# Reordering the Vector and Scalar work between the two spectral layers: early kernel regrouping, the second variance chain and the mode update

A Trainium2 kernel in raw Bass, reviewed for correctness before it was run.

## The reference

~~~python
import numpy as np
import jax
import jax.numpy as jnp
def _softmax(x, axis=-1):
    return jax.nn.softmax(x, axis=axis)
def _gelu(x):
    return jax.nn.gelu(x, approximate=True)
def _silu(x):
    return jax.nn.silu(x)
def _sigmoid(x):
    return jax.nn.sigmoid(x)
def _layernorm(x, axis=-1, eps=1e-5):
    m = jnp.mean(x, axis=axis, keepdims=True)
    v = jnp.var(x, axis=axis, keepdims=True)
    return (x - m) / jnp.sqrt(v + eps)
def _scatter_add(tgt, idx, src, axis=0):
    return tgt.at[idx].add(src)
def _segment_sum(src, seg, n):
    return jax.ops.segment_sum(src, seg, n)
kernel_name = 'mk_conv_preact_d2_conv_nhwc64_e7ce08'
def setup_inputs(seed: int = 0):
    np.random.seed(seed)
    _w = jnp.asarray
    def _rec_inputs():
        import jax
        import jax.numpy as jnp
        _gk = jax.random.key(seed)
        x = -0.000125 + 0.9999 * jax.random.normal(jax.random.fold_in(_gk, 1), (8, 256, 256, 64), jnp.float32)
        return x
    x = _rec_inputs()
    def _L0_conv_setup():
        import jax, jax.numpy as jnp
        import numpy as np
        MODES = 12
        IN_C = 64
        OUT_C = 64
        key = jax.random.key(seed)
        k1, k2, k3 = jax.random.split(key, 3)
        x = jax.random.normal(k1, (8, 256, 256, IN_C), dtype=jnp.float32)
        w_real = jax.random.normal(k2, (IN_C, OUT_C, MODES, MODES), dtype=jnp.float32) * 0.01
        w_imag = jax.random.normal(k3, (IN_C, OUT_C, MODES, MODES), dtype=jnp.float32) * 0.01
        return {'x': x, 'w_real': w_real, 'w_imag': w_imag}
    _L0_conv_all = _L0_conv_setup()
    _L0_conv_in = {k: v for k, v in _L0_conv_all.items() if k in ('w_real', 'w_imag', )}
    del _L0_conv_all
    def _L1_conv_setup():
        import jax, jax.numpy as jnp
        import numpy as np
        M0F, M0B, M1 = (16, 16, 17)
        key = jax.random.key(seed)
        k1, k2, k3 = jax.random.split(key, 3)
        X = jax.random.normal(k1, (16, 128, 128, 64), dtype=jnp.float32)
        kernel_re = jax.random.uniform(k2, (32, 17, 64, 64), dtype=jnp.float32)
        kernel_im = jax.random.uniform(k3, (32, 17, 64, 64), dtype=jnp.float32)
        return {'X': X, 'kernel_re': kernel_re, 'kernel_im': kernel_im}
    _L1_conv_all = _L1_conv_setup()
    _L1_conv_in = {k: v for k, v in _L1_conv_all.items() if k in ('kernel_re', 'kernel_im', )}
    del _L1_conv_all
    return {
        "x": x,
        "L0_conv_w_real": _L0_conv_in["w_real"],
        "L0_conv_w_imag": _L0_conv_in["w_imag"],
        "L1_conv_kernel_re": _L1_conv_in["kernel_re"],
        "L1_conv_kernel_im": _L1_conv_in["kernel_im"],
    }
def reference(x, L0_conv_w_real, L0_conv_w_imag, L1_conv_kernel_re, L1_conv_kernel_im):
    import jax
    import jax.numpy as jnp
    def _L0_conv_ref(x, w_real, w_imag):
        import jax, jax.numpy as jnp
        import numpy as np
        MODES = 12
        IN_C = 64
        OUT_C = 64
        xc = jnp.transpose(x, (0, 3, 1, 2)).astype(jnp.complex64)
        x_ft = jnp.fft.fft2(xc, axes=(-2, -1))
        x_ft = x_ft[:, :, :MODES, :MODES]
        w = w_real + 1j * w_imag
        out_ft = jnp.einsum('bcmn,comn->bomn', x_ft, w)
        B = x.shape[0]
        H, W = (x.shape[1], x.shape[2])
        out_full = jnp.zeros((B, OUT_C, H, W), dtype=jnp.complex64)
        out_full = out_full.at[:, :, :MODES, :MODES].set(out_ft)
        out = jnp.fft.ifft2(out_full, axes=(-2, -1))
        return jnp.transpose(jnp.real(out), (0, 2, 3, 1))
    def _L1_conv_ref(X, kernel_re, kernel_im):
        import jax, jax.numpy as jnp
        import numpy as np
        M0F, M0B, M1 = (16, 16, 17)
        kernel = kernel_re + 1j * kernel_im
        Co = kernel.shape[-2]
        s1, s2 = (X.shape[-3], X.shape[-2])
        Xf = jnp.fft.rfftn(X, axes=(-3, -2), norm='forward')
        Yf = jnp.zeros(Xf.shape[:-1] + (Co,), dtype=Xf.dtype)
        Yf = Yf.at[:, :M0F, :M1].set(jnp.einsum('xyij,bxyj->bxyi', kernel[:M0F, :M1], Xf[:, :M0F, :M1]))
        Yf = Yf.at[:, -M0B:, :M1].set(jnp.einsum('xyij,bxyj->bxyi', kernel[-M0B:, :M1], Xf[:, -M0B:, :M1]))
        return jnp.fft.irfftn(Yf, axes=(-3, -2), s=(s1, s2), norm='forward')
    def _gn(v, G=32, eps=1e-5):
        B_, H_, W_, C_ = v.shape
        g = v.reshape(B_, H_, W_, G, C_ // G)
        m = jnp.mean(g, axis=(1, 2, 4), keepdims=True)
        s = jnp.var(g, axis=(1, 2, 4), keepdims=True)
        return ((g - m) / jnp.sqrt(s + eps)).reshape(v.shape)
    def _ln_c(v, eps=1e-6):
        m = jnp.mean(v, axis=-1, keepdims=True)
        s = jnp.var(v, axis=-1, keepdims=True)
        return (v - m) / jnp.sqrt(s + eps)
    def _ln_t(v, eps=1e-5):
        m = jnp.mean(v, axis=-1, keepdims=True)
        s = jnp.var(v, axis=-1, keepdims=True)
        return (v - m) / jnp.sqrt(s + eps)
    def _to_tokens(v):
        B_, H_, W_, C_ = v.shape
        return v.reshape(B_, H_ * W_, C_)
    def _from_tokens(t, like):
        return t.reshape(like.shape)
    x = x + _L0_conv_ref(_gn(x), L0_conv_w_real, L0_conv_w_imag)
    x = x + _L1_conv_ref(_gn(x), L1_conv_kernel_re, L1_conv_kernel_im)
    return x
_drawn_inputs = setup_inputs
def setup_inputs(seed=0):
    import zlib
    import numpy as np
    out = dict(_drawn_inputs(seed))
    spreads = {}
    factors = {'L0_conv_w_real': 4.281, 'L0_conv_w_imag': 4.268}
    for name, (base, spread) in spreads.items():
        noise = np.random.default_rng([zlib.crc32(name.encode()), seed]).standard_normal(out[name].shape)
        drawn = base * np.exp(spread * noise) if base else spread * noise
        out[name] = jnp.asarray(drawn.astype(out[name].dtype))
    for name, factor in factors.items():
        out[name] = (out[name] * factor).astype(out[name].dtype)
    return out
~~~

## The kernel before

This version passed the check below.

Parts that the change does not touch are left out, as marked.

~~~python
from contextlib import ExitStack
import numpy as np
import concourse.bass as bass
from concourse import mybir
F32 = mybir.dt.float32
F32R = mybir.dt.float32r
ALU = mybir.AluOpType
ACT = mybir.ActivationFunctionType
AX = mybir.AxisListType
B, H, W, C = 8, 256, 256, 64
P = 128
HT = H // P
WF, WH = 2, W // 2
M0 = 12
MR, NR = 17, 17
MX = 2 * (MR - 1)
MODES = MX * NR
NPIX = H * W
G = C // 2
EPS = 1e-5
SLOTS = 8
WS = WH // SLOTS
SLOT = HT * WF * WS * C
WT = 8
TILES = WH // WT
HB = 2 * MR
NE, NO = NR // 2 + 1, NR // 2
CG = 4
GROUPS = C // CG
BANK = 512
CHUNK = 16
CHUNKS = MODES // CHUNK
KG = CHUNK // 4
WIDE = 4
QG = 8
QGROUPS = -(-HB // QG)
PIECES = SLOTS // 2
PW = 2 * WS
ZG = BANK // (WF * PW)
ZGROUPS = C // ZG
FT = SLOTS * HT * WF * 2
PT = FT // PIECES
ZBANKS = (2, 3, 0, 1)
LOW = 64
def columns(names_widths):
    at, out = 0, {}
    for name, width in names_widths:
        out[name] = (at, width)
        at += width
    return out, at
EARLY, EARLY_W = columns([("rows", HT * WF * 2 * HB), ("even", 2 * NE), ("odd", 2 * NO), ("turn", P), ("flip", P),
                          ("flipturn", P), ("minus_j", P), ("place_re", P), ("place_im", P), ("place_conj", P),
                          ("pair", P), ("pair_top", P), ("spread", P), ("ones", 1), ("eps", 1), ("minus_n_top", 1),
                          ("two_top", 1)])
STEPS = ["group_sums", "mean0", "meansq_x", "mean0_sq", "var0", "inv0", "dc0", "staged0", "staged0_dc", "y0_a",
         "y0_b", "yh", "yh_dc", "cross", "cross_yh", "add_dc", "quad", "dquad", "add_modes", "seed_n0", "seed",
         "mean1", "var1_part", "mean1_sq", "var1", "inv1", "inv1n", "add_n0", "add_conj", "dc1"]
AFTER = {name: i + 1 for i, name in enumerate(STEPS)}
LATE, LATE_W = columns([("ident", P)])
BACK, BACK_W = columns([("rows_high", HT * P), ("rows_low", HT * P), ("cols_high", W), ("cols_low", W)])
def rounded(a):
    bits = np.asarray(a, np.float32).view(np.uint32).astype(np.uint64)
    return ((bits + 0x7FF + ((bits >> 12) & 1)) & 0xFFFFF000).astype(np.uint32).view(np.float32).astype(np.float64)
def constants():
    early, late = np.zeros((P, EARLY_W)), np.zeros((P, LATE_W))
    def put(t, where, name, value, row=0):
        a, w = where[name]
        value = value.reshape(value.shape[0], -1)
        t[row:row + value.shape[0], a:a + value.shape[1]] = value
    m, n, h = np.arange(MR), np.arange(NR), np.arange(H)
    angle = 2 * np.pi * ((h[:, None] * m[None, :]) % H) / H
    basis = np.stack([np.cos(angle), np.sin(angle)], -1)
    rows = np.zeros((P, HT, WF, 2, MR, 2))
    for ht in range(HT):
        for wf in range(WF):
            for odd in range(2):
                rows[:, ht, wf, odd] = basis[ht * P:(ht + 1) * P] * (-1 if wf and odd else 1)
    put(early, EARLY, "rows", rows)
    put(early, EARLY, "even", basis[:WH, 0::2].transpose(0, 2, 1))
    put(early, EARLY, "odd", basis[:WH, 1::2].transpose(0, 2, 1))
    eye, none = np.eye(C), np.zeros((C, C))
    blocks = {"turn": [[none, -eye], [eye, none]], "flip": [[eye, none], [none, -eye]],
              "flipturn": [[none, eye], [eye, none]], "minus_j": [[none, eye], [-eye, none]]}
    for name, b in blocks.items():
        put(early, EARLY, name, np.block(b).T)
    put(early, EARLY, "place_re", np.hstack([0.5 * eye, none]))
    put(early, EARLY, "place_im", np.hstack([none, 0.5 * eye]))
# ... lines 88 to 91 left out
    put(early, EARLY, "spread", np.tile(np.kron(np.eye(G), np.ones((1, 2))), (1, 2)) / (2 * NPIX))
    put(early, EARLY, "ones", np.ones((P, 1)))
    put(early, EARLY, "eps", np.full((P, 1), EPS))
    top = np.repeat([1.0, 0.0], C)[:, None]
    put(early, EARLY, "minus_n_top", -NPIX * top)
# ... lines 97 to 107 left out
def spectral_layers(nc, x, w_re, w_im, k_re, k_im, early_c, late_c, back_c, out):
    ctx = ExitStack()
    with ctx:
        def sem(name):
            return ctx.enter_context(nc.semaphore(name))
# ... lines 113 to 129 left out
        banks = ctx.enter_context(nc.psum_tensor("banks", [P, 8, BANK], F32))
        def const(name, rows=P):
            t, where = (early, EARLY) if name in EARLY else (late, LATE)
            a, w = where[name]
# ... lines 134 to 138 left out
        xpos = ring[:, :].rearrange("p (hf pos g two) -> p hf g pos two", hf=2, g=G, two=2)
        xmv = xm[:, :].rearrange("p (m n b) -> p m n b", n=NR, b=B)
        def part(a, w, rows=P):
            return arena[0:rows, a:a + w], a + w
# ... lines 143 to 157 left out
        sumsqv = sumsq.rearrange("p (b g) -> p b g", b=B)
        L0 = M0 * M0
        w0, at0 = part(0, C * L0)
        xs0, at0x = part(at0, L0 * 2 * B)
        y0, at1 = part(at0x, L0 * 2 * B, C)
        yh, at1 = part(at1, L0 * B)
        tmp, at1 = part(at1, L0 * B)
        w0v = w0.rearrange("p (o f) -> p o f", f=L0)
        xs0v = xs0.rearrange("p (m n v b) -> p m n v b", m=M0, n=M0, v=2)
        xs0f = xs0.rearrange("p (f v b) -> p f v b", v=2, b=B)
        y0v = y0.rearrange("p (m n vb) -> p m n vb", m=M0, n=M0)
        y0f = y0.rearrange("p (f v b) -> p f v b", v=2, b=B)
        res, atr = part(0, MODES * 2 * B, C)
# ... lines 171 to 177 left out
        assert at3 <= arena.shape[1]
        rawv = raw.rearrange("p (k g ri e j) -> p k g ri e j", k=2, g=KG, ri=2, e=2)
        raw2v = raw2.rearrange("p (k g e rj) -> p k g e rj", k=2, g=KG, e=2)
        ktv = kt.rearrange("p (k f i) -> p k f i", k=2, f=CHUNK)
        xstv = xst.rearrange("p (k f v b) -> p k f v b", k=2, f=CHUNK, v=2)
# ... lines 183 to 189 left out
        def vec(i, rows=P):
            return small[0:rows, i * B:(i + 1) * B]
        gsum, mean0, mean0_sq, var0, std0, inv0, dc0, quad, dquad = (vec(i) for i in range(9))
        mean1, mean1_sq, var1, std1, inv1, inv1n, meansq_x = (vec(i) for i in range(9, 16))
        row_basis_loaded, consts_loaded, back_loaded = sem("row_basis_loaded"), sem("consts_loaded"), sem("back_loaded")
        pads_cleared = sem("pads_cleared")
# ... lines 196 to 201 left out
        w0_loaded = sem("w0_loaded")
        pe_mix, act_mix, dve_mix = sem("pe_mix"), sem("act_mix"), sem("dve_mix")
        y0_done, y0_stored = sem("y0_done"), sem("y0_stored")
        res_cleared = sem("res_cleared")
        k_loaded = [sem(f"k_loaded{i}") for i in range(2)]
        regrouped_act, regrouped_dve = sem("regrouped_act"), sem("regrouped_dve")
        kt_done, kt_act, kt_dve = sem("kt_done"), sem("kt_act"), sem("kt_dve")
        staged, turned_done, turned_stored = sem("staged"), sem("turned_done"), sem("turned_stored")
        mixed, summed = sem("mixed"), sem("summed")
# ... lines 211 to 221 left out
        def _(sp):
# ... lines 223 to 246 left out
            def load_k(k, i):
                for ri in range(2):
                    src = k_dram[ri][k] if isinstance(k, int) else \
                        k_dram[ri][bass.ds(k, 1)].rearrange("k p g ej -> p (k g) ej")
                    sp.dma_start(rawv[:, i, :, ri].rearrange("p g e j -> p g (e j)"), src).then_inc(k_loaded[i], 16)
            sp.wait_ge(y0_done, 5)
            load_k(0, 0)
            load_k(1, 1)
            with sp.Fori(1, CHUNKS // 2) as kk:
                for i in range(2):
                    sp.wait_ge(regrouped_act, (kk - 1) * 2 + i + 1)
                    sp.wait_ge(regrouped_dve, (kk - 1) * 2 + i + 1)
                    load_k(2 * kk + i, i)
            def write_out(b, s, k):
# ... lines 261 to 275 left out
            with sp.Fori(1, B - 1) as k:
                image(k, k - 1, True)
            image(B - 1, B - 2, False)
            for s in range(SLOTS):
                sp.wait_ge(stored[s], B * 32)
        @block.tensor
        def _(pe):
            row_basis = const("rows").rearrange("p (ht wf k) -> p ht wf k", ht=HT, wf=WF)
            def row_product(b, t, i):
                ht, wf = i // WF, i % WF
# ... lines 286 to 294 left out
            def turn_group(b, g, first):
# ... lines 296 to 303 left out
                for j in range(CG):
                    last = nc.tensor.transpose(banks[:, 4 + g % 2, j * 2 * HB:(j + 1) * 2 * HB],
                                               rows_f[:, g * CG + j, :], const("ident")[0:2 * HB, 0:2 * HB])
                last.then_inc(turned, 1)
            def column_mode(b, i, first, wide=False):
                if i == 0:
                    pe.wait_ge(turn_stored, b * GROUPS + GROUPS)
# ... lines 311 to 320 left out
            def complex_modes(b):
                pe.wait_ge(cols_stored, b * 2 + 2)
                for minus, mats in ((0, ("ident", "turn")), (1, ("flip", "flipturn"))):
                    for q in range(2):
                        src = cols_fv[:, q, 16:0:-1, :] if minus else cols_fv[:, q, 0:16, :]
                        last = nc.tensor.matmul(banks[:, 4 + minus, 0:MODES // 2], const(mats[q]), src,
                                                start=(q == 0), stop=(q == 1))
                    last.then_inc(modes_done, 1)
# ... lines 329 to 349 left out
            with pe.Fori(2, B) as b:
                forward(b, False)
            for g in range(GROUPS):
                turn_group(B - 1, g, False)
            for i in range(2 * MR):
                column_mode(B - 1, i, False, wide=True)
            complex_modes(B - 1)
            pe.wait_ge(sumsq_done, B)
            pe.wait_ge(cols_stored, 2 * B)
            for b in range(B):
                last = nc.tensor.matmul(banks[0:G, 6, b:b + 1], sumsqv[:, b, :], const("ones"), start=True, stop=True)
            last.then_inc(pe_mix, 1)
            pe.wait_ge(modes_stored, 2 * B)
            nc.tensor.matmul(banks[:, 7, 0:B], const("pair_top"), xm[:, 0:B], start=True, stop=True)
            pe.wait_ge(dve_mix, AFTER["group_sums"])
            nc.tensor.matmul(banks[:, 7, B:2 * B], const("spread", G), gsum[0:G], start=True, stop=True
                             ).then_inc(pe_mix, 1)
            pe.wait_ge(dve_mix, AFTER["staged0_dc"])
            for t in range(3):
                nc.tensor.matmul(banks[:, t, 0:48 * B], const("minus_j"), xs0f[:, t * 48:(t + 1) * 48, 0, :],
                                 start=True, stop=True).then_inc(pe_mix, 1)
            pe.wait_ge(w0_loaded, 64)
            for t in range(5):
                f0, f1 = t * 32, min(t * 32 + 32, L0)
                pe.wait_ge(act_mix, 2 + (f1 - 1) // 48)
                for f in reversed(range(f0, f1)):
                    a = max(f0, f - WIDE + 1)
# ... lines 377 to 379 left out
            pe.wait_ge(y0_stored, 3)
            pe.wait_ge(dve_mix, AFTER["y0_b"])
            for t in range(3):
                for v, name in enumerate(("place_re", "place_im")):
                    nc.tensor.matmul(banks[:, t, 0:48 * B], const(name, C), y0f[:, t * 48:(t + 1) * 48, v, :],
                                     start=(v == 0), stop=(v == 1))
            for v, name in enumerate(("place_re", "place_conj")):
                last = nc.tensor.matmul(banks[:, 3, 0:(M0 - 1) * B], const(name, C),
                                        y0v[:, M0 - 1:0:-1, 0, v * B:(v + 1) * B], start=(v == 0), stop=(v == 1))
            last.then_inc(pe_mix, 1)
            pe.wait_ge(dve_mix, AFTER["dquad"])
            nc.tensor.matmul(banks[:, 4, 0:B], const("pair_top"), xm[:, 0:B], start=True, stop=True)
            nc.tensor.matmul(banks[:, 4, B:2 * B], const("pair"), dquad, start=True, stop=True).then_inc(pe_mix, 1)
            def prepare(k, i, reused):
                pe.wait_ge(regrouped_act, k + 1)
                pe.wait_ge(regrouped_dve, k + 1)
                if reused:
                    pe.wait_ge(kt_act, k - 1)
                    pe.wait_ge(kt_dve, k - 1)
                for e in range(2):
                    for g in range(KG):
                        last = nc.tensor.transpose(banks[:, 2 * i + e, g * P:(g + 1) * P], raw2v[:, i, g, e, :],
                                                   const("ident"))
                    last.then_inc(kt_done, 1)
                pe.wait_ge(staged, k + 1)
                if reused:
                    pe.wait_ge(turned_stored, k - 1)
                nc.tensor.matmul(banks[:, 4 + i, 0:CHUNK * B], const("minus_j"), xstv[:, i, :, 0, :],
                                 start=True, stop=True).then_inc(turned_done, 1)
            def mix(k, i, reused):
                pe.wait_ge(kt_act, k + 1)
                pe.wait_ge(kt_dve, k + 1)
                pe.wait_ge(turned_stored, k + 1)
                if reused:
                    pe.wait_ge(summed, k - 1)
                for f in reversed(range(CHUNK)):
# ... lines 416 to 418 left out
                last.then_inc(mixed, 1)
            prepare(0, 0, False)
            prepare(1, 1, False)
            mix(0, 0, False)
            prepare(2, 0, True)
            mix(1, 1, False)
            with pe.Fori(1, CHUNKS // 2 - 1) as kk:
                prepare(2 * kk + 1, 1, True)
# ... lines 427 to 431 left out
            mix(CHUNKS - 1, 1, True)
            def turn_basis(k, j, first=False):
                if j == 0:
                    pe.wait_ge(tb_ready, k + 1)
                if j >= 4:
                    pe.wait_ge(q_low, k * QGROUPS + j - 3)
                a = j * QG * 2 * NR
                last = nc.tensor.matmul(banks[:, j % 4, 0:C], early[0:C, a:a + P], const("ident")[0:C, 0:C],
                                        start=True, stop=True)
                for c in range(1, min(QG, HB - j * QG)):
                    last = nc.tensor.transpose(banks[0:2 * NR, j % 4, c * C:(c + 1) * C], tbf[:, j * QG + c, :],
                                               const("ident")[0:C, 0:C])
                last.then_inc(q_done, 1)
            def columns_group(k, n, first=False):
                j, zg = n // ZGROUPS, n % ZGROUPS
                if n == 0:
# ... lines 448 to 459 left out
                last.then_inc(z_done, 1)
            def rows_tile(k, t, first=False):
                j, s, ht, wf, wh = t // PT, t // 8, t // 4 % 2, t // 2 % 2, t % 2
                if t % PT == 0:
# ... lines 464 to 491 left out
            with pe.Fori(1, B - 1) as k:
                inverse(k, False, True)
            inverse(B - 1, False, False)
        @block.scalar
        def _(act):
            def store_rows(b, t, reused):
                act.wait_ge(rows_done, b * TILES + t + 1)
                if reused and t == 0:
                    act.wait_ge(turned, b * GROUPS)
                nc.scalar.copy(rows_f[:, :, t * WT:(t + 1) * WT].rearrange("k c w -> k w c"),
                               banks[0:2 * HB, t % 4, :].rearrange("k (w c) -> k w c", c=C)).then_inc(rows_stored, 1)
            def store_turned(b, g, reused):
                act.wait_ge(turned, b * GROUPS + g + 1)
                if reused and g == 0:
                    act.wait_ge(cols_done, b)
                nc.scalar.copy(rows_tv[:, :, g * CG:(g + 1) * CG].rearrange("w k c -> w c k"),
                               banks[:, 4 + g % 2, 0:CG * 2 * HB].rearrange("w (c k) -> w c k", c=CG)
                               ).then_inc(turn_stored, 1)
            def store_columns(b, reused):
                act.wait_ge(cols_done, b + 1)
                if reused:
                    act.wait_ge(modes_done, 2 * b)
                for odd, n in ((0, NE), (1, NO)):
                    nc.scalar.copy(cols_fv[:, :, :, odd::2].rearrange("p q m n -> p m q n"),
                                   banks[:, 6 + odd, 0:MR * 2 * n].rearrange("p (m q n) -> p m q n", m=MR, q=2)
                                   ).then_inc(cols_stored, 1)
            def store_modes(b):
                act.wait_ge(modes_done, 2 * b + 2)
                for minus in range(2):
                    dst = xm[:, :].rearrange("p (f b) -> p f b", b=B)[:, minus * MODES // 2:(minus + 1) * MODES // 2,
# ... lines 522 to 524 left out
            for t in range(TILES):
                store_rows(0, t, False)
            act.wait_ge(back_loaded, 16)
            nc.scalar.copy(back[:, :], back_raw).then_inc(split_ready, 1)
            def forward(b, first):
                for g in range(GROUPS):
                    store_turned(b - 1, g, not first)
                for t in range(11):
                    store_rows(b, t, True)
                store_columns(b - 1, not first)
                for t in range(11, 13):
                    store_rows(b, t, True)
                store_modes(b - 1)
                for t in range(13, TILES):
                    store_rows(b, t, True)
            forward(1, True)
            with act.Fori(2, B) as b:
                forward(b, False)
            for g in range(GROUPS):
                store_turned(B - 1, g, True)
            store_columns(B - 1, True)
            store_modes(B - 1)
            act.wait_ge(dve_mix, AFTER["var0"])
            nc.scalar.activation(std0, var0, ACT.Sqrt, bias=const("eps")).then_inc(act_mix, 1)
            for t in range(3):
                act.wait_ge(pe_mix, 3 + t)
                nc.scalar.copy(xs0f[:, t * 48:(t + 1) * 48, 1, :],
                               banks[:, t, 0:48 * B].rearrange("p (f b) -> p f b", b=B)).then_inc(act_mix, 1)
            for t, n in ((0, 32), (2, 32), (4, 16)):
                act.wait_ge(y0_done, t + 1)
                nc.scalar.copy(y0[:, t * BANK:t * BANK + n * 2 * B], banks[0:C, 3 + t, 0:n * 2 * B]
                               ).then_inc(y0_stored, 1)
            act.wait_ge(dve_mix, AFTER["var1"])
            nc.scalar.activation(std1, var1, ACT.Sqrt, bias=const("eps")).then_inc(act_mix, 1)
            def regroup(k, i, loads, reused):
                act.wait_ge(k_loaded[i], loads * 32)
                if reused:
                    act.wait_ge(kt_done, 2 * k - 2)
                nc.scalar.copy(raw2v[:, i, :, :, 0:C], rawv[:, i, :, 0]).then_inc(regrouped_act, 1)
            def prepare(k, i, reused):
                act.wait_ge(kt_done, 2 * k + 1)
                if reused:
                    act.wait_ge(mixed, k - 1)
                nc.scalar.copy(ktv[:, i, :, 0::2], banks[:, 2 * i, :].rearrange("p (f i) -> p f i", f=CHUNK)
                               ).then_inc(kt_act, 1)
                act.wait_ge(turned_done, k + 1)
                nc.scalar.copy(xstv[:, i, :, 1, :], banks[:, 4 + i, 0:CHUNK * B].rearrange("p (f b) -> p f b", b=B)
                               ).then_inc(turned_stored, 1)
            act.wait_ge(pe_mix, 6)
            act.wait_ge(dve_mix, AFTER["seed"])
            regroup(0, 0, 1, False)
            regroup(1, 1, 1, False)
            prepare(0, 0, False)
            regroup(2, 0, 2, True)
            prepare(1, 1, False)
            with act.Fori(1, CHUNKS // 2 - 1) as kk:
                regroup(2 * kk + 1, 1, kk + 1, True)
                prepare(2 * kk, 0, True)
                regroup(2 * kk + 2, 0, kk + 2, True)
                prepare(2 * kk + 1, 1, True)
            regroup(CHUNKS - 1, 1, CHUNKS // 2, True)
            prepare(CHUNKS - 2, 0, True)
            prepare(CHUNKS - 1, 1, True)
            def turned_high(k, j):
                n = min(QG, HB - j * QG)
                act.wait_ge(q_done, k * QGROUPS + j + 1)
                nc.scalar.copy(qsv[0:2 * NR, :, j * QG:j * QG + n].rearrange("nb o k -> nb k o"),
                               banks[0:2 * NR, j % 4, 0:n * C].rearrange("nb (k o) -> nb k o", o=C)
                               ).then_inc(q_high, 1)
            def columns_high(k, n):
                j, zg = n // ZGROUPS, n % ZGROUPS
                act.wait_ge(z_done, k * PIECES * ZGROUPS + n + 1)
                nc.scalar.copy(zg_view[0:HB, j % 2, zg * ZG:(zg + 1) * ZG, :],
                               banks[0:HB, ZBANKS[n % 4], :].rearrange("p (o x) -> p o x", o=ZG)).then_inc(z_high, 1)
            def inverse(k, more):
                for n in range(ZGROUPS, PIECES * ZGROUPS):
                    columns_high(k, n)
                if more:
                    for j in range(QGROUPS):
                        turned_high(k + 1, j)
                    for n in range(ZGROUPS):
                        columns_high(k + 1, n)
            act.wait_ge(pads_cleared, 1)
            for j in range(QGROUPS):
                turned_high(0, j)
            act.wait_ge(pads_cleared, 2)
            for n in range(ZGROUPS):
                columns_high(0, n)
            act.wait_ge(pads_cleared, 3)
            inverse(0, True)
            with act.Fori(1, B - 1) as k:
                inverse(k, True)
            inverse(B - 1, False)
        @block.gpsimd
        def _(pool):
# ... lines 620 to 627 left out
        @block.vector
        def _(dve):
            def statistics(b):
                for hf in range(2):
                    for s in range(4 * hf, 4 * hf + 4):
                        dve.wait_ge(x_loaded[s], b * 32 + 32)
                    for g in range(G):
                        last = nc.vector.bn_stats(bnv[:, hf, g, :], xpos[:, hf, g])
                    last.then_inc(stats_done, TILES // 2)
                dve.wait_ge(stats_done, b * TILES + TILES)
                nc.vector.tensor_tensor(sqa.rearrange("p (x y) -> p x y", y=2), bns[:, :, :, 1], bns[:, :, :, 1],
                                        ALU.mult).then_inc(stat_step, 1)
                dve.wait_ge(stat_step, 2 * b + 1)
                nc.vector.scalar_tensor_tensor(sqb.rearrange("p (x y) -> p x y", y=2),
                                               sqa.rearrange("p (x y) -> p x y", y=2), float(SLOTS // 2 * SLOT // C),
                                               bns[:, :, :, 2], ALU.mult, ALU.add).then_inc(stat_step, 1)
                dve.wait_ge(stat_step, 2 * b + 2)
                nc.vector.tensor_reduce(sumsqv[:, bass.ds(b, 1), :].rearrange("p b g -> p (b g)"),
                                        sqb.rearrange("p (hf g eo) -> p g hf eo", hf=2, g=G), AX.XY,
                                        ALU.add).then_inc(sumsq_done, 1)
            with dve.Fori(0, B) as b:
                statistics(b)
            done = [0]
            def step(name, ins):
                done[0] += 1
                assert AFTER[name] == done[0]
                ins.then_inc(dve_mix, 1)
            def after(name):
                dve.wait_ge(dve_mix, AFTER[name])
            v = nc.vector
            dve.wait_ge(pe_mix, 1)
            step("group_sums", v.tensor_copy(gsum[0:G], banks[0:G, 6, 0:B]))
            dve.wait_ge(pe_mix, 2)
            step("mean0", v.tensor_copy(mean0, banks[:, 7, 0:B]))
            step("meansq_x", v.tensor_copy(meansq_x, banks[:, 7, B:2 * B]))
            after("meansq_x")
            step("mean0_sq", v.tensor_tensor(mean0_sq, mean0, mean0, ALU.mult))
            after("mean0_sq")
            step("var0", v.tensor_tensor(var0, meansq_x, mean0_sq, ALU.subtract))
            dve.wait_ge(act_mix, 1)
            step("inv0", v.reciprocal(inv0, std0))
            dve.wait_ge(modes_stored, 2 * B)
            step("dc0", v.scalar_tensor_tensor(dc0, mean0, const("minus_n_top"), xm[:, 0:B], ALU.mult, ALU.add))
            after("dc0")
            step("staged0", v.tensor_tensor(xs0v[:, :, :, 0, :], xmv[:, 0:M0, 0:M0, :],
                                            inv0.rearrange("p (m n b) -> p m n b", m=1, n=1
                                                           ).broadcast_to([P, M0, M0, B]), ALU.mult))
            after("staged0")
            step("staged0_dc", v.tensor_tensor(xs0[:, 0:B], dc0, inv0, ALU.mult))
            for t, name in ((1, "y0_a"), (3, "y0_b")):
                dve.wait_ge(y0_done, t + 1)
                step(name, v.tensor_copy(y0[:, t * BANK:(t + 1) * BANK], banks[0:C, 3 + t, :]))
            dve.wait_ge(pe_mix, 6)
            step("yh", v.tensor_copy(yh.rearrange("p (t f) -> p t f", t=3), banks[:, 0:3, 0:48 * B]))
            after("yh")
            step("yh_dc", v.tensor_scalar(yh[:, 0:B], banks[:, 0, 0:B], const("two_top"), None, ALU.mult))
            after("yh_dc")
            xsel = xmv[:, 0:M0, 0:M0, :].rearrange("p m n b -> p m (n b)")
            yhm = yh.rearrange("p (m nb) -> p m nb", m=M0)
            step("cross", v.scalar_tensor_tensor(tmp.rearrange("p (m nb) -> p m nb", m=M0), xsel, 2.0, yhm,
                                                 ALU.mult, ALU.add))
            after("cross")
            step("cross_yh", v.tensor_tensor(tmp, tmp, yh, ALU.mult))
            step("add_dc", v.tensor_tensor(xm[:, 0:B], xm[:, 0:B], yh[:, 0:B], ALU.add))
            after("add_dc")
            step("quad", v.tensor_reduce(quad, tmp.rearrange("p (f b) -> p b f", b=B), AX.X, ALU.add))
            after("quad")
            step("dquad", v.scalar_tensor_tensor(dquad, quad, 2.0, tmp[:, 0:B], ALU.mult, ALU.subtract))
            step("add_modes", v.tensor_tensor(xmv[:, 0:M0, 1:M0, :], xmv[:, 0:M0, 1:M0, :],
                                              yhm[:, :, B:].rearrange("p m (n b) -> p m n b", b=B), ALU.add))
            dve.wait_ge(y0_stored, 3)
            dve.wait_ge(res_cleared, 1)
            resm = res.rearrange("p (m n vb) -> p m n vb", m=MX, n=NR)
            step("seed_n0", v.tensor_scalar(resm[:, 0:M0, 0, :], y0v[:, :, 0, :], 1.0 / NPIX, None, ALU.mult))
            step("seed", v.tensor_scalar(resm[:, 0:M0, 1:M0, :], y0v[:, :, 1:M0, :], 0.5 / NPIX, None, ALU.mult))
            dve.wait_ge(pe_mix, 7)
            step("mean1", v.tensor_copy(mean1, banks[:, 4, 0:B]))
            step("var1_part", v.scalar_tensor_tensor(inv1, banks[:, 4, B:2 * B], 1.0 / NPIX, meansq_x, ALU.mult,
                                                     ALU.add))
            after("var1_part")
            step("mean1_sq", v.tensor_tensor(mean1_sq, mean1, mean1, ALU.mult))
            after("mean1_sq")
            step("var1", v.tensor_tensor(var1, inv1, mean1_sq, ALU.subtract))
            dve.wait_ge(act_mix, 5)
            step("inv1", v.reciprocal(inv1, std1))
            after("inv1")
            step("inv1n", v.tensor_scalar(inv1n, inv1, 1.0 / NPIX, None, ALU.mult))
            step("add_n0", v.tensor_tensor(xmv[:, 1:M0, 0, :], xmv[:, 1:M0, 0, :], yhm[:, 1:, 0:B], ALU.add))
            step("add_conj", v.tensor_tensor(xmv[:, MX - M0 + 1:MX, 0, :], xmv[:, MX - M0 + 1:MX, 0, :],
                                             banks[:, 3, 0:(M0 - 1) * B].rearrange("p (m b) -> p m b", b=B), ALU.add))
            step("dc1", v.scalar_tensor_tensor(xm[:, 0:B], mean1, const("minus_n_top"), xm[:, 0:B], ALU.mult,
                                               ALU.add))
            after("dc1")
            xf = xm[:, :].rearrange("p (f b) -> p f b", b=B)
            def regroup(k, i, loads, reused):
                dve.wait_ge(k_loaded[i], loads * 32)
                if reused:
                    dve.wait_ge(kt_done, 2 * k - 2)
                v.tensor_copy(raw2v[:, i, :, :, C:2 * C], rawv[:, i, :, 1]).then_inc(regrouped_dve, 1)
            def stage(k, i, reused):
                if reused:
                    dve.wait_ge(mixed, k - 1)
                v.tensor_tensor(xstv[:, i, :, 0, :], xf[:, bass.ds(k * CHUNK, CHUNK), :],
                                inv1n.rearrange("p (f b) -> p f b", f=1).broadcast_to([P, CHUNK, B]), ALU.mult
                                ).then_inc(staged, 1)
            def store_kernels(k, i):
                dve.wait_ge(kt_done, 2 * k + 2)
                v.tensor_copy(ktv[:, i, :, 1::2], banks[:, 2 * i + 1, :].rearrange("p (f i) -> p f i", f=CHUNK)
                              ).then_inc(kt_dve, 1)
            def add_up(k, i):
                dve.wait_ge(mixed, k + 1)
                dst = resf[:, bass.ds(k * CHUNK, CHUNK), :]
                v.tensor_tensor(dst, dst, banks[0:C, 6 + i, 0:CHUNK * 2 * B].rearrange("p (f vb) -> p f vb", f=CHUNK),
                                ALU.add).then_inc(summed, 1)
            regroup(0, 0, 1, False)
            regroup(1, 1, 1, False)
            stage(0, 0, False)
            store_kernels(0, 0)
            stage(1, 1, False)
            regroup(2, 0, 2, True)
            store_kernels(1, 1)
            stage(2, 0, True)
            add_up(0, 0)
            regroup(3, 1, 2, True)
            store_kernels(2, 0)
            with dve.Fori(1, CHUNKS // 2 - 1) as kk:
                stage(2 * kk + 1, 1, True)
                add_up(2 * kk - 1, 1)
                regroup(2 * kk + 2, 0, kk + 2, True)
                store_kernels(2 * kk + 1, 1)
                stage(2 * kk + 2, 0, True)
                add_up(2 * kk, 0)
                regroup(2 * kk + 3, 1, kk + 2, True)
                store_kernels(2 * kk + 2, 0)
            stage(CHUNKS - 1, 1, True)
            add_up(CHUNKS - 3, 1)
            store_kernels(CHUNKS - 1, 1)
            add_up(CHUNKS - 2, 0)
            add_up(CHUNKS - 1, 1)
            dve.wait_ge(summed, CHUNKS)
            v.memset(tb[:, 0, 1], 0.0).then_inc(tb_cleared, 1)
            dve.wait_ge(tb_cleared, 1)
            def bases(k, b):
                plus = resv[:, 1:MR - 1, :, :, bass.ds(b, 1)].rearrange("o m n v b -> o m v (n b)")
                minus = resv[:, MR:MX, :, :, bass.ds(b, 1)].rearrange("o m n v b -> o m v (n b)")
                edge = resv[:, 0:MR:MR - 1, :, :, bass.ds(b, 1)].rearrange("o m n v b -> o m v (n b)")
# ... lines 774 to 780 left out
                dve.wait_ge(tb_minus, k + 1)
                v.tensor_tensor(inner[:, :, 0], inner[:, :, 0], plus, ALU.add)
                v.tensor_tensor(inner[:, :, 1, 0], inner[:, :, 1, 0], plus[:, :, 1], ALU.add)
                v.tensor_tensor(inner[:, :, 1, 1], inner[:, :, 1, 1], plus[:, :, 0], ALU.subtract
                                ).then_inc(tb_ready, 1)
# ... lines 786 to 797 left out
            def add_field(k, t):
# ... lines 799 to 802 left out
                dst = xs[:, s, ht, wf, wh * WT:(wh + 1) * WT, :]
                v.tensor_tensor(dst, dst, banks[:, 4 + t % 4, :].rearrange("p (w c) -> p w c", c=C), ALU.add
                                ).then_inc(added, 1)
            def image(k, more):
# ... lines 807 to 828 left out
            with dve.Fori(1, B - 1) as k:
                image(k, True)
            image(B - 1, False)
_INS = ["x", "L0_conv_w_real", "L0_conv_w_imag", "L1_conv_kernel_re", "L1_conv_kernel_im"]
def kernel(**inputs):
# ... lines 834 to 836 left out
    from concourse.bass_utils import run_bass_kernel_spmd as _run
    nc = _bacc.Bacc("TRN2", target_bir_lowering=False, num_devices=1, dynamic_dma_scratch_size=1024)
    early_c, late_c, back_c = constants()
    arrays = {name: _np.ascontiguousarray(inputs[name]) for name in _INS}
    arrays["early_c"], arrays["late_c"], arrays["back_c"] = early_c, late_c, back_c
    args = [nc.dram_tensor(f"in_{n}", a.shape, _mybir.dt.from_np(a.dtype), kind="ExternalInput").ap()
            for n, a in arrays.items()]
    out = nc.dram_tensor("out_0", (B, H, W, C), _mybir.dt.float32, kind="ExternalOutput").ap()
# ... lines 845 to 848 left out
~~~

## The change

The change shortens the serial stretch between the first layer's mixing and the second layer's chunk loop. The first two kernel-chunk regroups on the Vector engine move up into the gaps of the second normalisation's statistics. On the Scalar engine the second square root now follows the first regroup. The large `add_modes` update leaves the path to the variance and runs while the square root is computed, so the Tensor engine can begin transposing chunk 0 earlier.

~~~diff
--- before.py
+++ after.py
@@ -52,10 +52,10 @@
                           ("flipturn", P), ("minus_j", P), ("place_re", P), ("place_im", P), ("place_conj", P),
                           ("pair", P), ("pair_top", P), ("spread", P), ("ones", 1), ("eps", 1), ("minus_n_top", 1),
                           ("two_top", 1)])
 STEPS = ["group_sums", "mean0", "meansq_x", "mean0_sq", "var0", "inv0", "dc0", "staged0", "staged0_dc", "y0_a",
-         "y0_b", "yh", "yh_dc", "cross", "cross_yh", "add_dc", "quad", "dquad", "add_modes", "seed_n0", "seed",
-         "mean1", "var1_part", "mean1_sq", "var1", "inv1", "inv1n", "add_n0", "add_conj", "dc1"]
+         "y0_b", "yh", "yh_dc", "cross", "cross_yh", "add_dc", "quad", "dquad", "seed_n0", "seed", "mean1",
+         "var1_part", "mean1_sq", "var1", "add_modes", "inv1", "inv1n", "add_n0", "add_conj", "dc1"]
 AFTER = {name: i + 1 for i, name in enumerate(STEPS)}
 LATE, LATE_W = columns([("ident", P)])
 BACK, BACK_W = columns([("rows_high", HT * P), ("rows_low", HT * P), ("cols_high", W), ("cols_low", W)])
 def rounded(a):
@@ -553,10 +553,8 @@
             for t, n in ((0, 32), (2, 32), (4, 16)):
                 act.wait_ge(y0_done, t + 1)
                 nc.scalar.copy(y0[:, t * BANK:t * BANK + n * 2 * B], banks[0:C, 3 + t, 0:n * 2 * B]
                                ).then_inc(y0_stored, 1)
-            act.wait_ge(dve_mix, AFTER["var1"])
-            nc.scalar.activation(std1, var1, ACT.Sqrt, bias=const("eps")).then_inc(act_mix, 1)
             def regroup(k, i, loads, reused):
                 act.wait_ge(k_loaded[i], loads * 32)
                 if reused:
                     act.wait_ge(kt_done, 2 * k - 2)
@@ -572,8 +570,10 @@
                                ).then_inc(turned_stored, 1)
             act.wait_ge(pe_mix, 6)
             act.wait_ge(dve_mix, AFTER["seed"])
             regroup(0, 0, 1, False)
+            act.wait_ge(dve_mix, AFTER["var1"])
+            nc.scalar.activation(std1, var1, ACT.Sqrt, bias=const("eps")).then_inc(act_mix, 1)
             regroup(1, 1, 1, False)
             prepare(0, 0, False)
             regroup(2, 0, 2, True)
             prepare(1, 1, False)
@@ -654,8 +654,13 @@
                 ins.then_inc(dve_mix, 1)
             def after(name):
                 dve.wait_ge(dve_mix, AFTER[name])
             v = nc.vector
+            def regroup(k, i, loads, reused):
+                dve.wait_ge(k_loaded[i], loads * 32)
+                if reused:
+                    dve.wait_ge(kt_done, 2 * k - 2)
+                v.tensor_copy(raw2v[:, i, :, :, C:2 * C], rawv[:, i, :, 1]).then_inc(regrouped_dve, 1)
             dve.wait_ge(pe_mix, 1)
             step("group_sums", v.tensor_copy(gsum[0:G], banks[0:G, 6, 0:B]))
             dve.wait_ge(pe_mix, 2)
             step("mean0", v.tensor_copy(mean0, banks[:, 7, 0:B]))
@@ -692,23 +697,25 @@
             after("add_dc")
             step("quad", v.tensor_reduce(quad, tmp.rearrange("p (f b) -> p b f", b=B), AX.X, ALU.add))
             after("quad")
             step("dquad", v.scalar_tensor_tensor(dquad, quad, 2.0, tmp[:, 0:B], ALU.mult, ALU.subtract))
-            step("add_modes", v.tensor_tensor(xmv[:, 0:M0, 1:M0, :], xmv[:, 0:M0, 1:M0, :],
-                                              yhm[:, :, B:].rearrange("p m (n b) -> p m n b", b=B), ALU.add))
             dve.wait_ge(y0_stored, 3)
             dve.wait_ge(res_cleared, 1)
             resm = res.rearrange("p (m n vb) -> p m n vb", m=MX, n=NR)
             step("seed_n0", v.tensor_scalar(resm[:, 0:M0, 0, :], y0v[:, :, 0, :], 1.0 / NPIX, None, ALU.mult))
             step("seed", v.tensor_scalar(resm[:, 0:M0, 1:M0, :], y0v[:, :, 1:M0, :], 0.5 / NPIX, None, ALU.mult))
+            regroup(0, 0, 1, False)
             dve.wait_ge(pe_mix, 7)
             step("mean1", v.tensor_copy(mean1, banks[:, 4, 0:B]))
             step("var1_part", v.scalar_tensor_tensor(inv1, banks[:, 4, B:2 * B], 1.0 / NPIX, meansq_x, ALU.mult,
                                                      ALU.add))
             after("var1_part")
             step("mean1_sq", v.tensor_tensor(mean1_sq, mean1, mean1, ALU.mult))
             after("mean1_sq")
             step("var1", v.tensor_tensor(var1, inv1, mean1_sq, ALU.subtract))
+            regroup(1, 1, 1, False)
+            step("add_modes", v.tensor_tensor(xmv[:, 0:M0, 1:M0, :], xmv[:, 0:M0, 1:M0, :],
+                                              yhm[:, :, B:].rearrange("p m (n b) -> p m n b", b=B), ALU.add))
             dve.wait_ge(act_mix, 5)
             step("inv1", v.reciprocal(inv1, std1))
             after("inv1")
             step("inv1n", v.tensor_scalar(inv1n, inv1, 1.0 / NPIX, None, ALU.mult))
@@ -718,13 +725,8 @@
             step("dc1", v.scalar_tensor_tensor(xm[:, 0:B], mean1, const("minus_n_top"), xm[:, 0:B], ALU.mult,
                                                ALU.add))
             after("dc1")
             xf = xm[:, :].rearrange("p (f b) -> p f b", b=B)
-            def regroup(k, i, loads, reused):
-                dve.wait_ge(k_loaded[i], loads * 32)
-                if reused:
-                    dve.wait_ge(kt_done, 2 * k - 2)
-                v.tensor_copy(raw2v[:, i, :, :, C:2 * C], rawv[:, i, :, 1]).then_inc(regrouped_dve, 1)
             def stage(k, i, reused):
                 if reused:
                     dve.wait_ge(mixed, k - 1)
                 v.tensor_tensor(xstv[:, i, :, 0, :], xf[:, bass.ds(k * CHUNK, CHUNK), :],
@@ -738,10 +740,8 @@
                 dve.wait_ge(mixed, k + 1)
                 dst = resf[:, bass.ds(k * CHUNK, CHUNK), :]
                 v.tensor_tensor(dst, dst, banks[0:C, 6 + i, 0:CHUNK * 2 * B].rearrange("p (f vb) -> p f vb", f=CHUNK),
                                 ALU.add).then_inc(summed, 1)
-            regroup(0, 0, 1, False)
-            regroup(1, 1, 1, False)
             stage(0, 0, False)
             store_kernels(0, 0)
             stage(1, 1, False)
             regroup(2, 0, 2, True)
~~~

## The check

The check is the build for the chip, then a run in the instruction-level simulator with its race detector on. The run must end, and the outputs must be finite and agree with the reference within bounds. The ways it can end:

A. it passes
B. a data race: two accesses to the same memory (SBUF, PSUM or DRAM) that nothing orders, a PSUM bank conflict among them
C. a semaphore race: a wait that different increments can meet, or an increment or clear that is not ordered with a wait and can change what the wait sees
D. deadlock or hang: instructions wait on each other for ever, whether the build finds the cycle, the simulator stops, or the run times out
E. NaN or inf turns up in an output or on the way
F. wrong values: finite, but they differ from the reference by more than the check allows
G. a read of memory that was never written or still holds another tile's data, or an access out of bounds
H. the build refuses the kernel: no space, an operand or instruction that the hardware rules do not allow, or a check of the builder such as low-precision accumulation
I. the chip stops the program with an error

## The review, before the run

**Step numbering.** The new `STEPS` order is dquad 18, seed_n0 19, seed 20, mean1 21, var1_part 22, mean1_sq 23, var1 24, add_modes 25, inv1 26, through dc1 30. The code calls `step` in that order, so `assert AFTER[name] == done[0]` holds. Visible waiters use names, so they follow. Tensor waits up to `dquad` keep their old values.

**Deadlock.**
- DVE `regroup(0, 0)` needs `k_loaded[0]` at 32. SP issues that load after `y0_done` 5.
- `pe_mix` 7 needs only `dquad`, and Tensor reaches it before `prepare(0, 0, False)`.
- ACT does regroup 0, waits for `var1`, takes the square root (`act_mix` 1+3+1 = 5), then does regroup 1.
- DVE waits for `act_mix` 5 after `var1`. Nothing before the square root depends on that wait. There is no cycle.

**Load semaphores.** `load_k(2, 0)` can now start earlier, but still needs both `regrouped_act` and `regrouped_dve` at 1. No increment from the second load can satisfy the first wait of 32.

**PSUM.** Chunk 0's transposes now start before the statistics end.
- They write banks 0 and 1. The last DVE readers there are `yh` and `yh_dc`, both before `seed`, and ACT's regroup waits for `seed`.
- `mean1` and `var1_part` read bank 4, and `add_conj` reads bank 3. Tensor writes those banks only after `pe.wait_ge(staged, k + 1)`. `stage(0, 0, False)` follows `after("dc1")`, so both are protected.

**Arena overlays.** This is the real risk, because the placement lines are omitted.
- First-layer columns: w0 0–9216, xs0 to 11520, y0 to 13824, yh to 14976, tmp to 16128.
- `res` ends at 8704. If raw, raw2, kt and xst follow in the order of their views, raw ends at 10752, raw2 at 12800, kt at 14848 and xst at 15360.
- raw lies over w0 and xs0 only, which agrees with SP's `y0_done` 5 wait.
- raw2 covers the tail of xs0 and part of y0. DVE has already waited for `pe_mix` 6, so Tensor has finished reading both. ACT waits for `pe_mix` 6 and `seed`.
- kt slot 0 is 12800–13824, ending exactly where yh begins. ACT may write it while `add_modes` and `add_n0` still read yh; under this order they do not meet.
- kt slot 1 overlaps yh. It needs `kt_done` 3, behind Tensor's wait for `staged` 1 and so behind `dc1`.
- xst is first written by `stage`, after `dc1`.
- With xst placed before kt, slot 0 would overlap yh and this would be a race.

**Least trusted place.** DVE `regroup(0, 0, 1, False)` follows `seed` directly, with no `after("seed")`. raw2 slot 0 (10752–11776) overlaps the first 256 columns of y0. The regroup writes y0 columns 64–127 and 192–255 in its `C:2 * C` halves, which `seed` has just read; `seed_n0` also read f = 12 there. This is a write after a read on one in-order engine. The Trainium skill's VectorE page reports stale results for same-engine read-after-write, whereas here the older instruction's reads come first. A detector that demands a semaphore for every same-engine pair would report it. The visible code shows no clear unguarded precedent. `regroup(1, 1)` follows `after("mean1_sq")`, so it is clear.

**xm.** `add_modes` writes n ≥ 1, while `pair_top` reads m = 0, n = 0, so they are disjoint. `cross`, the earlier reader, has completed. `after("dc1")` covers every update before `stage` reads xm.

**inv1.** The scratch value is read by `var1`, and the reciprocal overwrites it only after `act_mix` 5. This is safe.

**Values, shapes and dtypes.** All expressions are unchanged. `var1` uses mean1, meansq_x and dquad, none of which depends on `add_modes`. No new tile or operand form appears.

Chances: A 0.63, B 0.28, C 0.01, D 0.02, E 0.01, F 0.03, G 0.01, H 0.01, I 0.00.

Forecast: A

## The result

The version failed with a data race.

~~~text
RaceCondition: Single-core race (core 0)
WRITE(arena_52) without proper synchronization with prior op READ(arena_52) which is DVE instruction #555, but this WRITE is only synchronized with DVE instructions through #553.
Prior Instruction I-5133 : DVE TensorScalarPtr wait:S[res_cleared]>=1 out=[dt.float32@arena_52_set:[[16896, 64], [272, 12], [1, 16]]] in=[dt.float32@arena_52_set+11520:[[16896, 64], [192, 12], [1, 16]], 0.0000152587890625] op0=AluOpType.mult reverse0=False op1=AluOpType.bypass reverse1=False apply_transpose=False is_tensor_scalar_addr=False is_scalar_tensor_tensor=False is_tensor_tensor_scan=False negate_second_output=False  update:S[dve_mix]++1
Current Instruction I-5136 : DVE TensorCopy wait:S[k_loaded0]>=32 out=[dt.float32@arena_52_set+11584:[[16896, 128], [128, 8], [1, 64]]] in=[dt.float32@arena_52_set+9344:[[16896, 128], [256, 4], [1, 128]]]  update:S[regrouped_dve]++1
~~~

## The repair

A later version passed the same check. Against the failing version:

~~~diff
--- before.py
+++ after.py
@@ -568,18 +568,19 @@
                 act.wait_ge(turned_done, k + 1)
                 nc.scalar.copy(xstv[:, i, :, 1, :], banks[:, 4 + i, 0:CHUNK * B].rearrange("p (f b) -> p f b", b=B)
                                ).then_inc(turned_stored, 1)
             act.wait_ge(pe_mix, 6)
             act.wait_ge(dve_mix, AFTER["seed"])
             regroup(0, 0, 1, False)
             act.wait_ge(dve_mix, AFTER["var1"])
             nc.scalar.activation(std1, var1, ACT.Sqrt, bias=const("eps")).then_inc(act_mix, 1)
             regroup(1, 1, 1, False)
+            act.wait_ge(dve_mix, AFTER["add_n0"])
             prepare(0, 0, False)
             regroup(2, 0, 2, True)
             prepare(1, 1, False)
             with act.Fori(1, CHUNKS // 2 - 1) as kk:
                 regroup(2 * kk + 1, 1, kk + 1, True)
                 prepare(2 * kk, 0, True)
                 regroup(2 * kk + 2, 0, kk + 2, True)
                 prepare(2 * kk + 1, 1, True)
             regroup(CHUNKS - 1, 1, CHUNKS // 2, True)
@@ -697,18 +698,19 @@
             after("add_dc")
             step("quad", v.tensor_reduce(quad, tmp.rearrange("p (f b) -> p b f", b=B), AX.X, ALU.add))
             after("quad")
             step("dquad", v.scalar_tensor_tensor(dquad, quad, 2.0, tmp[:, 0:B], ALU.mult, ALU.subtract))
             dve.wait_ge(y0_stored, 3)
             dve.wait_ge(res_cleared, 1)
             resm = res.rearrange("p (m n vb) -> p m n vb", m=MX, n=NR)
             step("seed_n0", v.tensor_scalar(resm[:, 0:M0, 0, :], y0v[:, :, 0, :], 1.0 / NPIX, None, ALU.mult))
             step("seed", v.tensor_scalar(resm[:, 0:M0, 1:M0, :], y0v[:, :, 1:M0, :], 0.5 / NPIX, None, ALU.mult))
+            after("seed")
             regroup(0, 0, 1, False)
             dve.wait_ge(pe_mix, 7)
             step("mean1", v.tensor_copy(mean1, banks[:, 4, 0:B]))
             step("var1_part", v.scalar_tensor_tensor(inv1, banks[:, 4, B:2 * B], 1.0 / NPIX, meansq_x, ALU.mult,
                                                      ALU.add))
             after("var1_part")
             step("mean1_sq", v.tensor_tensor(mean1_sq, mean1, mean1, ALU.mult))
             after("mean1_sq")
             step("var1", v.tensor_tensor(var1, inv1, mean1_sq, ALU.subtract))
~~~

## Which parts matter

Each of these was run through the same check:

- only the part of the repair at lines 577 to 577 (from `prepare(0, 0, False)`) of the failing version: failed with a data race, as before
- only the part of the repair at lines 706 to 706 (from `regroup(0, 0, 1, False)`) of the failing version: failed with a data race, as before

## Why

**The reported fault.** The change moves `regroup(0, 0, 1, False)` to directly behind the two seed steps, with no wait on `dve_mix` between them. The prior instruction in the message is `seed_n0`. It reads arena column 11520 with a step of 192, twelve times 16 columns, and scales by 1/65536, which is `y0v[:, :, 0, :]` times `1.0 / NPIX`. The printed `part` calls put `y0` at 9216 + 2304 = 11520.

The current instruction is the regroup. It writes `raw2v[:, 0, :, :, C:2 * C]` from column 11584, eight runs of 64 with a step of 128. Subtracting `C` puts `raw2` at 11520 as well, so its slot 0 lies over the first 1024 columns of `y0`.

Counted from 11520, the regroup writes 64–127, 192–255, 320–383, and so on up to 960–1023. `seed_n0` reads 0–15, 192–207, 384–399, 576–591, 768–783 and 960–975, with later rows beyond the slot. They meet at 192, 576 and 960, which are m = 1, 3 and 5.

The last wait of the Vector engine on its own steps before this point is `after("quad")`. The waits on `y0_stored`, `res_cleared` and `k_loaded[0]` say nothing about the completion of the seeds. This fits "only synchronized with DVE instructions through #553" against a read at #555. In the old order the regroup stood behind `after("dc1")`, which covered both seeds.

The Scalar half of the same regroup is ordered by `act.wait_ge(dve_mix, AFTER["seed"])`. The Vector half had no counterpart.

**The repair.** `after("seed")` makes the Vector engine wait until both seeds have completed before it overwrites `y0`. That is a real ordering and removes the reported pair.

Run alone, this line still failed with a data race, so a second race exists. Its message is not printed. The best reading is that the Scalar engine's `prepare(0, 0, False)` writes `ktv` slot 0 over `yh` while the Vector engine still has to read `yh`.

Formerly that write was ordered through a chain: `dc1`, then the Vector regroup, `regrouped_dve`, the transposes, and `kt_done`. With the regroup moved ahead of `add_modes` and `add_n0`, `kt_done` can reach 1 before either has read `yh`.

The added `act.wait_ge(dve_mix, AFTER["add_n0"])` names the last reader of `yh`, since `add_conj` and `dc1` do not touch it. The slot arithmetic agrees: if `kt` follows `raw2` directly, slot 0 spans 13568–14592 and `yh` starts at 13824. The placement of `kt` is on lines left out, so this overlap is inferred.

Run alone, the Scalar wait failed too, because it does nothing for the seeds. Both lines are needed. The wait cannot deadlock: `add_n0` needs `act_mix` 5, and the square root stands before the new wait in the Scalar engine's order.

**Not involved.** The renumbering of `STEPS` and the place of the square root cause neither race. Moving `add_modes` only adds a second late reader of `yh`; `add_n0` was already late.

**Not settled.** The instruction pair reported by each partial run is not shown.

## On a chip

Nothing shown says that the reported pair does harm: it is a write after a read on one engine, and the stale results that the skill's VectorE page measures are reads after writes. The second race, if it is the Scalar write over `yh` as inferred, is between engines that run in parallel, which the skill's architecture overview calls a real hazard; `add_modes` or `add_n0` could then add kernel data to the modes. No run on a chip is shown.

## The review in hindsight

The review found the exact place and the missing `after("seed")`, then chose A. The step that went wrong is "This is a write after a read on one in-order engine", given enough weight to put A first. Whether the race detector accepts program order on one engine was raised and left unsettled.

The visible code leaned against that. `after("staged0")` and `after("yh")` each guard a write after a write on the Vector engine that program order already has. `cross` reads the m = 0, n = 0 block of `xm`, and `after("cross")` stands before `add_dc` overwrites it. In `statistics`, `stat_step` is waited for before the next trip overwrites `bns` and `sqa`. These last two waits also serve reads after writes, so they are weaker evidence. The review noted "no clear unguarded precedent" and gave it too little weight. The change also kept a wait on `seed` for the Scalar half and left the Vector half without one, an asymmetry worth following.

The placement of `raw2` and `kt` was a stated guess, since those lines are left out, and the review did name the overlap of `kt` slot 0 with `yh` as a race under another placement. It could still have traced that the old order protected `add_n0`'s read of `yh` only through the regroup standing behind `after("dc1")`.

## What to carry to other kernels

When an instruction moves earlier, list the waits it used to stand behind and ask which of its own writes, and which writes of engines released by its semaphore, they were ordering. Overlaid buffers need this for every late reader of the old contents. This check reported a write after a read on one engine where no semaphore wait covered the reader, so program order does not close the suspicion. After finding one lost ordering, look for a second: here neither wait alone was enough.
